# A change to a kernel

A Trainium2 kernel in raw Bass. Each change is traced through the code before it is run; then its result is given, and at the end why.

## The inputs

From the reference program:

~~~python
kernel_name = 'mk_prb_d1_jaxref_r8_f0dc4b'
~~~

The reference program's inputs, by name, type and shape:

~~~text
L0_attn_x: float32 [16, 256, 128]
L0_attn_in_proj_w: float32 [384, 128]
L0_attn_in_proj_b: float32 [384]
L0_attn_out_w: float32 [128, 128]
L0_attn_out_b: float32 [128]
L0_ffn_router_w: float32 [4, 128, 4]
L0_ffn_router_b: float32 [4, 4]
L0_ffn_ln_g: float32 [4, 4, 128]
L0_ffn_ln_b: float32 [4, 4, 128]
L0_ffn_w1: float32 [4, 4, 128, 512]
L0_ffn_b1: float32 [4, 4, 512]
L0_ffn_w2: float32 [4, 4, 512, 128]
L0_ffn_b2: float32 [4, 4, 128]
~~~

## The kernel

This version passes the check below. Parts that the changes do not touch are left out, as marked.

~~~python
import concourse.bass as bass
from concourse import mybir
from contextlib import ExitStack
def attention_and_experts_kernel(
    nc: bass.Bass,
    x_dram: bass.AP,
    in_proj_w: bass.AP,
    in_proj_b: bass.AP,
    out_w: bass.AP,
    out_b: bass.AP,
    router_w: bass.AP,
    router_b: bass.AP,
# ... lines 13 to 19 left out
):
# ... lines 21 to 26 left out
    B, S, D = x_dram.shape
    P = 128
    TB = S // P
    NT = B * TB
    L, E, _, F = w1_dram.shape
    FC = F // P
    GT = 4
    NG = NT // GT
    GN = GT * P
    EPS = 1e-5
# ... lines 37 to 39 left out
    SEL = TOP + 1
    CH = 4
    HC = NH // CH
    QC = HC * TOP
    SCALE = float(HD) ** -0.5
    HIGH = 0xFFFFF000
    K_TOP = 2
    LX = 2
    NX = LX * NG
    x_v = x_dram.rearrange("b (t p) h -> p (b t) h", p=P)
    out_v = out_dram.rearrange("b (t p) h -> p (b t) h", p=P)
    ctx = ExitStack()
    with ctx:
        def sb(name, shape, dt=fp32):
            return ctx.enter_context(nc.sbuf_tensor(name, shape, dt))
        def sem(name):
            return ctx.enter_context(nc.semaphore(name))
        x_in = sb("x_in", [P, NT, D])
        xn_all = sb("xn_all", [P, NT, D])
        state = sb("state", [P, NT, D])
        raw = sb("raw", [P, L * E * 2 * F])
        raw_v = raw[:].rearrange("p (l w e f) -> p l w e f", w=2, e=E, f=F)
        w1_raw = raw_v[:, :, 0]
        w2_raw = raw_v[:, :, 1]
        w1_hi = sb("w1_hi", [P, E, F], fp32r)
        w1_lo = sb("w1_lo", [P, E, F], fp32r)
        w1_gs = [sb(f"w1_g{i}", [P, F]) for i in range(2)]
        w2 = sb("w2", [P, E, FC, D])
        NB1 = L * E * FC
        COL_G, COL_B, COL_B1, COL_QKV = 0, L * E, 2 * L * E, 2 * L * E + NB1
# ... lines 70 to 76 stand in the diff
        rw_hi = sb("rw_hi", [P, LE1], fp32r)
        rw_lo = sb("rw_lo", [P, LE1], fp32r)
        rb = sb("rb", [P, LE1])
        rw_sum = sb("rw_sum", [P, LE1])
        b2 = sb("b2", [E, L + 1, D])
        proj = sb("proj", [P, 4, D])
# ... lines 83 to 88 stand in the diff
        slot = sb("slot", [P, SEL])
# ... lines 90 to 96 stand in the diff
        xT_lo = [sb(f"xT_lo{i}", [P, GN], fp32r) for i in range(2)]
        hid = [sb(f"hid{i}", [P, FC, GN]) for i in range(2)]
        stats = sb("stats", [P, GT, 6])
        mv = sb("mv", [P, GT, 2])
        ve = sb("ve", [P, GT])
        sd = sb("sd", [P, GT])
# ... lines 103 to 109 left out
        place = sb("place", [P, GT, E])
        chosen = sb("chosen", [P, GT, E])
        two = sb("two", [P, GT])
# ... lines 113 to 123 stand in the diff
        lane2 = sb("lane2", [P, GT, 2])
        mean = sb("mean", [P, GT])
        dev = sb("dev", [P, GT, D])
        q0 = sb("q0", [P, GT, D])
        q_hi = sb("q_hi", [P, GT, D])
# ... lines 129 to 133 left out
        var = sb("var", [P, GT])
        sqs = [sb(f"sqs{i}", [P, GT]) for i in range(7)]
        norm2 = sb("norm2", [P, GT])
# ... lines 137 to 142 left out
        root0 = sb("root0", [P, GT])
# ... lines 144 to 159 left out
        onehotT = [carve(S) for _ in range(2)]
# ... lines 161 to 164 left out
        mx = carve(CH)
# ... lines 166 to 171 left out
        ctxT = carve(SEL)
        res = carve(D)
        meanT = [carve(SEL) for _ in range(2)]
        bank = [ctx.enter_context(nc.psum_tensor(f"bank{i}", [P, GN], fp32)) for i in range(8)]
        h_ps = [bank[0], bank[1], bank[2], bank[0]]
        y_ps = bank[3:5]
        a_ps, t_ps, m_ps = bank[5], bank[6], bank[7]
        ld_x = [sem(f"ld_x{g}") for g in range(NG)]
        ld_rows = sem("ld_rows")
        ld_w1, ld_w2 = ([sem(f"ld_w{w}_{l}") for l in range(L)] for w in (1, 2))
        ld_proj, ld_small = sem("ld_proj"), sem("ld_small")
        pool_seq = sem("pool_seq")
        pool_const = sem("pool_const")
        pool_w2 = sem("pool_w2")
        pool_bias = sem("pool_bias")
        pool_alone = sem("pool_alone")
        pool_sd0 = sem("pool_sd0")
        pool_grp = sem("pool_grp")
        pool_sd = sem("pool_sd")
# ... lines 191 to 200 stand in the diff
        dve_xhat = sem("dve_xhat")
# ... lines 202 to 206 left out
        dve_y = sem("dve_y")
        dve_square = sem("dve_square")
        dve_xn = sem("dve_xn")
        pe_setup = sem("pe_setup")
        pe_b1 = sem("pe_b1")
# ... lines 212 to 215 left out
        pe_h = [sem(f"pe_h{f}") for f in range(FC)]
        pe_y = sem("pe_y")
        act_h = [sem(f"act_h{f}") for f in range(FC)]
        act_th = sem("act_th")
        act_seq = sem("act_seq")
        act_xn0 = sem("act_xn0")
# ... lines 222 to 225 left out
        act_kv = sem("act_kv")
        dve_onehot = sem("dve_onehot")
        pe_xq = sem("pe_xq")
# ... lines 229 to 239 left out
        dve_cx = sem("dve_cx")
# ... lines 241 to 244 left out
        dve_final = sem("dve_final")
        st_out = sem("st_out")
        class Own:
# ... lines 248 to 256 left out
            def wait(self, n=None):
                n = self.n if n is None else n
                if n > 0:
                    self.eng.wait_ge(self.s, n)
            def clear(self):
# ... lines 262 to 267 stand in the diff
            def load_x(g):
                sp.dma_start(x_in[:, g * GT:(g + 1) * GT, :],
                             x_v[:, g * GT:(g + 1) * GT, :]).then_inc(ld_x[g], 16)
            load_x(0)
            sp.dma_start(rows[COL_G:COL_B, :], ln_g.rearrange("l e h -> (l e) h")).then_inc(ld_rows, 16)
            sp.dma_start(rows[COL_B:COL_B1, :], ln_b.rearrange("l e h -> (l e) h")).then_inc(ld_rows, 16)
            sp.dma_start(rows[COL_B1:COL_QKV, :],
                         b1_dram.rearrange("l e (c p) -> (l e c) p", p=P)).then_inc(ld_rows, 16)
            sp.dma_start(rows[COL_QKV:NCOL, :],
# ... lines 277 to 292 stand in the diff
            act.dma_start(rw[:, 0:L * E], router_w.rearrange("l h e -> h l e")).then_inc(ld_small, 16)
            act.dma_start(rb[:, 0:L * E],
# ... lines 295 to 318 stand in the diff
            def keep_xbT(b2_):
                act.wait_ge(pe_row, b2_)
                nc.scalar.copy(xbT[:], t_ps[:, S:2 * S]).then_inc(act_xbT, 1)
            def keep_kv(b2_, s):
                act.wait_ge(pe_kv, b2_)
                nc.scalar.activation(kT[s][:], t_ps[:, 0:S], ACT.Identity,
                                     bias=cols[:, COL_QKV + 1:COL_QKV + 2])
                nc.scalar.copy(v[s][:].rearrange("p t h -> p (t h)"), t_ps[:, S:2 * S]).then_inc(act_kv, 1)
            def keep_res(b1):
                act.wait_ge(pe_res, b1)
                nc.scalar.copy(res[0:SEL, :], a_ps[0:SEL, 0:D]).then_inc(act_res, 1)
            def exponentials(b1):
                act.wait_ge(dve_mx, b1)
                for c in range(CH):
                    ins = nc.scalar.activation(
                        prob[0:QC, c, :], (a_ps, m_ps)[c // 2][0:QC, (c % 2) * S:(c % 2 + 1) * S], ACT.Exp,
                        bias=nmx[0:QC, c:c + 1], scale=SCALE, accum_out=den[0:QC, c:c + 1])
                ins.then_inc(act_exp, 1)
# ... lines 337 to 354 stand in the diff
                            act.wait_ge(pe_y, c[e])
                        act.wait_ge(pe_h[f], c[e])
                        nc.scalar.activation(
                            hid[e % 2][:, f, :], h_ps[f][:], ACT.Gelu,
                            bias=bias_l[:, e * FC + f:e * FC + f + 1],
                        ).then_inc(act_h[f], 1)
                    if attend and e == 0:
                        keep_xbT(b2_)
                        keep_res(b1)
                    if attend and e == 1:
# ... lines 365 to 383 stand in the diff
            own = Own(pool, pool_seq)
            def select(t, compare, fill, base, pattern, mult):
                return own(nc.gpsimd.affine_select(out=t, in_=t, compare_op=compare, fill=fill, base=base,
# ... lines 387 to 392 stand in the diff
            own(nc.gpsimd.memset(mean_col[:], 1.0 / S))
            own(nc.gpsimd.memset(top_row[:], 1.0))
            own(nc.gpsimd.memset(half[:], 0.5))
            own(nc.gpsimd.memset(rw[:, L * E:], 0.0))
            own(nc.gpsimd.memset(rb[:, L * E:], 0.0))
            own(nc.gpsimd.memset(b2[:, L, :], 0.0))
            own(nc.gpsimd.iota(slot[:], pattern=[[1, SEL]], base=0, channel_multiplier=0,
# ... lines 400 to 405 stand in the diff
            own(nc.gpsimd.memset(top_row[:, TOP:SEL], 0.0))
            own.wait()
# ... lines 408 to 419 stand in the diff
                nc.gpsimd.tensor_copy(xn_all[:, bass.ds(tile, GT), :], xn[:]).then_inc(pool_xn, 1)
            def take(tile, s):
# ... lines 422 to 434 stand in the diff
                nc.gpsimd.tensor_copy(state[:, bass.ds(tile, GT), :], grp[s][:]).then_inc(pool_store, 1)
            def bring(row, s):
                nc.gpsimd.tensor_copy(xb[s][:], xn_all[:, bass.ds(row * TB, TB), :])
# ... lines 438 to 505 stand in the diff
            own = Own(dve, dve_seq)
            def wide(t, n, m=D):
                return t.unsqueeze(2).to_broadcast([P, n, m])
            def exact_variance(tile):
                xg = x_in[:, bass.ds(tile, GT), :]
# ... lines 511 to 570 left out
            def exact_remainder():
                last = [None] * GT
# ... lines 573 to 580 left out
            def exact_quotient(g1):
# ... lines 582 to 586 left out
                dve.wait_ge(dve_xn, g1)
                k = own(V.tensor_tensor(rem[:], xn[:], xn[:], ALU.mult))
                own.wait(k)
                k = own(V.tensor_reduce(win[:], rem[:].rearrange("p t (w k) -> p t w k", w=4), X, ALU.add))
                own.wait(k)
                own(V.tensor_reduce(norm2[:], win[:], X, ALU.add), dve_square)
            def exact_norm(count, tile):
                dve.wait_ge(pool_root, count)
# ... lines 595 to 602 stand in the diff
                own(V.tensor_tensor(w1_lo[:, e], w1_g[:], w1_hi[:, e].bitcast(fp32), ALU.subtract), dve_w1)
            def group_stats(s, n2):
                dve.wait_ge(pool_grp, n2)
# ... lines 606 to 612 left out
            def normalise(s, n1, n2):
                dve.wait_ge(pool_sd, n2)
                own(V.reciprocal(rsd[:], sd[:]))
                own.wait()
                if n1 is not None:
                    dve.wait_ge(pe_xT, n1)
                for t in range(GT):
                    ins = V.tensor_scalar(xhat[:, t], grp[s][:, t], mv[:, t, 0:1], rsd[:, t:t + 1],
                                          ALU.subtract, ALU.mult)
                    own(ins, dve_xhat) if t == GT - 1 else own(ins)
            def split_xT(s, n2):
                dve.wait_ge(pe_xT, n2)
                own(V.tensor_copy(xT_hi[s][:], t_ps[:]))
                own.wait()
                own(V.tensor_tensor(xT_lo[s][:], t_ps[:], xT_hi[s][:].bitcast(fp32), ALU.subtract), dve_xT)
            def rank_experts(s, n2, col):
# ... lines 629 to 693 left out
            def keep_xq(b2_, s):
                dve.wait_ge(pe_xq, b2_)
                own(V.tensor_copy(xqT[:], t_ps[:, 0:SEL]))
                own(V.tensor_copy(meanT[s][:, TOP:SEL], t_ps[:, SEL:SEL + 1]))
                own(V.tensor_copy(onehotT[s][0:SEL, :], t_ps[0:SEL, P:P + S]), dve_xq)
            def spread_q(b2_, s):
                dve.wait_ge(pe_q, b2_)
                own(V.tensor_scalar(qT[:, 0:TOP], t_ps[:, 0:TOP], cols[:, COL_QKV:COL_QKV + 1], None, ALU.add))
                own.wait()
                own(V.tensor_tensor(qbd[s][:], qT[:, 0:TOP].unsqueeze(1).to_broadcast([P, NH, TOP]),
                                    heads[:], ALU.mult), dve_qbd)
# ... lines 705 to 721 left out
            def pick_heads(b1):
# ... lines 723 to 728 left out
                own(V.tensor_scalar(ctxT[:, 0:TOP], cx[:], cols[:, COL_QKV + 2:COL_QKV + 3], None,
                                    ALU.add), dve_cx)
            def add_attention(b1, tile):
                dve.wait_ge(pe_out, b1)
# ... lines 733 to 804 stand in the diff
                    maxima(b1)
                elif s == 0:
                    exact_root(n1)
# ... lines 808 to 863 stand in the diff
            pe.wait_ge(pool_const, 1)
            pe.wait_ge(ld_rows, 64)
            T.transpose(t_ps[:, 0:NCOL], rows[0:NCOL, :], ident[0:NCOL, 0:NCOL]).then_inc(pe_setup, 1)
            pe.wait_ge(ld_small, 64)
            T.matmul(y_ps[0][:, 0:LE1], ones[:], rw[:], start=True, stop=True).then_inc(pe_setup, 1)
            pe.wait_ge(dve_setup, 1)
            def transpose_x(n2, n1, b2_=None):
                pe.wait_ge(dve_xhat, n2)
                if n1 is not None:
                    pe.wait_ge(dve_xT, n1)
                if b2_ is not None:
                    pe.wait_ge(act_kv, b2_)
# ... lines 876 to 878 left out
            def route(s, n2, n1, col, b1=None):
# ... lines 880 to 891 left out
            def transpose_comb(s, n2):
                pe.wait_ge(dve_comb, n2)
                for t in range(GT):
                    ins = T.transpose(m_ps[0:E, t * P:(t + 1) * P], comb[s][:, t], ident[:])
                ins.then_inc(pe_combT, 1)
            def second_bias(n1, l):
                pe.wait_ge(pool_const, 1)
# ... lines 899 to 905 stand in the diff
                for f in range(FC):
                    if f == 0:
                        pe.wait_ge(act_h[FC - 1], c)
                    elif f == FC - 1:
                        pe.wait_ge(act_h[0], c1)
                    else:
                        pe.wait_ge(act_h[f], c)
# ... lines 913 to 915 left out
                    T.matmul(h_ps[f][:], lo, xT_hi[s][:], start=False, stop=True).then_inc(pe_h[f], 1)
            def outputs(e, c1, c2, w):
                pe.wait_ge(dve_y, c1)
                pe.wait_ge(pool_w2, w)
# ... lines 920 to 926 left out
            def row_first(b2_, s):
                pe.wait_ge(pool_row, b2_)
                for a in range(TB):
                    T.transpose(t_ps[:, a * P:(a + 1) * P], eb[s][:, a], ident[:])
                for a in range(TB):
                    ins = T.transpose(t_ps[:, S + a * P:S + (a + 1) * P], xb[s][:, a], ident[:])
                ins.then_inc(pe_row, 1)
            def row_kv(b2_):
                pe.wait_ge(act_xbT, b2_)
                pe.wait_ge(dve_onehot, b2_)
                T.matmul(t_ps[:, 0:S], projT[:, 1], xbT[:], start=True, stop=True)
                for a in range(TB):
                    ins = T.matmul(t_ps[:, S + a * D:S + (a + 1) * D], xbT[:, a * P:(a + 1) * P],
                                   projT[:, 2], start=True, stop=True)
                ins.then_inc(pe_kv, 1)
            def row_select(s):
                for a in range(TB):
                    T.transpose(t_ps[0:SEL, (1 + a) * P:(2 + a) * P], onehot[:, a], ident[:])
                for a in range(TB):
                    T.matmul(t_ps[:, 0:SEL], xb[s][:, a], onehot[:, a], start=(a == 0), stop=(a == TB - 1))
                for a in range(TB):
                    ins = T.matmul(t_ps[:, SEL:SEL + 1], xb[s][:, a], mean_col[:], start=(a == 0), stop=(a == TB - 1))
                ins.then_inc(pe_xq, 1)
            def row_q(b2_):
                pe.wait_ge(dve_xq, b2_)
                T.matmul(t_ps[:, 0:SEL], projT[:, 0], xqT[:], start=True, stop=True).then_inc(pe_q, 1)
# ... lines 953 to 959 left out
            def transpose_prob(b1):
                pe.wait_ge(dve_prob, b1)
                for a, ps in enumerate((a_ps, m_ps)):
                    for c in range(CH):
                        ins = T.transpose(ps[:, c * QC:(c + 1) * QC], prob[0:QC, c, a * P:(a + 1) * P],
                                          ident[0:QC, 0:QC])
                ins.then_inc(pe_pT, 1)
            def contexts(b1, s):
# ... lines 968 to 970 left out
                T.matmul(a_ps[:, 0:NH * TOP], v[s][:, 1], pT[:, 1], start=False, stop=True).then_inc(pe_cx, 1)
            def results(b1, s):
                T.matmul(a_ps[0:SEL, 0:D], meanT[s][:], ident[:], start=True, stop=False)
                T.matmul(a_ps[0:SEL, 0:D], top_row[:], ob[:], start=False, stop=False)
                T.matmul(a_ps[0:SEL, 0:D], ctxT[:], projT[:, 3], start=False, stop=True).then_inc(pe_res, 1)
            def spread_results(b1, s):
                pe.wait_ge(act_res, b1)
                for a in range(TB):
# ... lines 979 to 996 stand in the diff
                    pe.wait_ge(dve_qbd, b1)
                    row_first(b2_, 1 - s)
                    pe.wait_ge(dve_cx, b1)
# ... lines 1000 to 1005 left out
                if attend:
                    pe.wait_ge(dve_out, b1)
                    pe.wait_ge(dve_z, n1)
                    row_scores(s)
                    row_kv(b2_)
                hidden(s, 2, c[3], c[4], w[2])
                outputs(1, c[2], c[3], w[1])
# ... lines 1013 to 1055 stand in the diff
_INS = ["L0_attn_x", "L0_attn_in_proj_w", "L0_attn_in_proj_b", "L0_attn_out_w", "L0_attn_out_b",
        "L0_ffn_router_w", "L0_ffn_router_b", "L0_ffn_ln_g", "L0_ffn_ln_b", "L0_ffn_w1", "L0_ffn_b1",
# ... lines 1058 to 1074 left out
~~~

## The check

Each version is built for the chip and then run in the instruction-level simulator with its race detector on. The run must end, and the outputs must be finite and agree with the reference within bounds. A version can fail by a data race, a semaphore race, a deadlock, NaN or inf, wrong values, a read of memory that it has not written, or a refusal by the build. The simulator fills memory that was never written with NaN and refuses most reads of bytes that still belong to an earlier tile.

## Change 1, to the kernel above

~~~diff
--- before.py
+++ after.py
@@ -70,7 +70,9 @@
         NCOL = COL_QKV + 3
         rows = sb("rows", [P, P])
         cols = sb("cols", [P, NCOL])
-        bias1 = sb("bias1", [P, NB1])
+        ln_b_diag = sb("ln_b_diag", [P, L * E, L * E])
+        bias_rows = sb("bias_rows", [L * E, F])
+        bias1 = sb("bias1", [P, L * E, FC])
         bias_l = sb("bias_l", [P, E * FC])
         LE1 = (L + 1) * E
         rw = sb("rw", [P, LE1])
@@ -83,6 +85,7 @@
         projT = sb("projT", [P, 4, D])
         ob = sb("ob", [1, D])
         ident = sb("ident", [P, P])
+        eye = sb("eye", [P, L * E, L * E])
         ones = sb("ones", [P, P])
         before4 = sb("before4", [P, E, E])
         before = sb("before", [P, TB, S])
@@ -90,7 +93,7 @@
         heads = sb("heads", [P, NH, TOP])
         mean_col = sb("mean_col", [P, 1])
         top_row = sb("top_row", [1, SEL])
-        half = sb("half", [P, NT])
+        half = sb("half", [P, GT])
         grp = [sb(f"grp{i}", [P, GT, D]) for i in range(2)]
         xhat = sb("xhat", [P, GT, D])
         xT_hi = [sb(f"xT_hi{i}", [P, GN], fp32r) for i in range(2)]
@@ -113,11 +116,12 @@
         comb = [sb(f"comb{i}", [P, GT, E]) for i in range(2)]
         combT = sb("combT", [E, GN])
         stats0 = sb("stats0", [P, GT, 6])
-        mv0 = sb("mv0", [P, NT, 2])
-        ve0 = sb("ve0", [P, NT])
-        sd0 = sb("sd0", [P, NT])
-        rsd0 = sb("rsd0", [P, NT])
-        nmean0 = sb("nmean0", [P, NT])
+        mv0 = sb("mv0", [P, GT, 2])
+        ve0 = sb("ve0", [P, GT])
+        sd0 = sb("sd0", [P, GT])
+        rsd0 = sb("rsd0", [P, GT])
+        nmean0 = sb("nmean0", [P, GT])
+        x_dev = sb("x_dev", [P, GT, D])
         lane = sb("lane", [P, GT, 16])
         lane8 = sb("lane8", [P, GT, 2, 4])
         lane4 = sb("lane4", [P, GT, 4])
@@ -191,10 +195,13 @@
         pool_root = sem("pool_root")
         pool_xn = sem("pool_xn")
         pool_store = sem("pool_store")
+        pool_out = sem("pool_out")
         dve_seq = sem("dve_seq")
         dve_setup = sem("dve_setup")
         dve_var0 = sem("dve_var0")
         dve_rsd0 = sem("dve_rsd0")
+        dve_diag = sem("dve_diag")
+        dve_brow = sem("dve_brow")
         dve_b1 = sem("dve_b1")
         dve_w1 = sem("dve_w1")
         dve_var = sem("dve_var")
@@ -262,6 +269,11 @@
                 self.wait()
                 self.eng.sem_clear(self.s)
                 self.n = 0
+        def load_w2(eng, l):
+            eng.dma_start(w2_raw[:, l].rearrange("p e (c h) -> p e c h", h=D),
+                          w2_dram[l].rearrange("e (c p) h -> p e c h", p=P)).then_inc(ld_w2[l], 16)
+        def snap(eng, x):
+            return x if isinstance(x, int) else eng.snap(x)
         block = ctx.enter_context(nc.Block())
         @block.sync
         def _(sp):
@@ -277,16 +289,24 @@
                          in_proj_b.rearrange("(c p) -> c p", p=P)).then_inc(ld_rows, 16)
             def load_w1(l):
                 sp.dma_start(w1_raw[:, l], w1_dram[l].rearrange("e p f -> p e f")).then_inc(ld_w1[l], 16)
+            load_x(1)
             load_w1(0)
-            for g in range(1, NG):
+            for g in range(2, NG):
                 load_x(g)
+            sp.dma_start(proj[:, 0:3, :], in_proj_w.rearrange("(c p) h -> p c h", p=P)).then_inc(ld_proj, 16)
+            sp.dma_start(proj[:, 3, :], out_w).then_inc(ld_proj, 16)
             for l in range(1, L):
                 load_w1(l)
-            for g in range(NG):
-                sp.wait_ge(dve_final, g + 1)
-                sp.dma_start(out_v[:, g * GT:(g + 1) * GT, :],
-                             x_in[:, g * GT:(g + 1) * GT, :]).then_inc(st_out, 16)
-            sp.wait_ge(st_out, 16 * NG)
+            for l in range(1, L):
+                load_w2(sp, l)
+            with sp.Fori(0, NG - 1) as g:
+                sp.wait_ge(pool_out, sp.snap(g + 1))
+                sp.dma_start(out_v[:, bass.ds(g * GT, GT), :], x_in[:, bass.ds(g * GT, GT), :]).then_inc(st_out, 16)
+            for t in range(GT):
+                tile = (NG - 1) * GT + t
+                sp.wait_ge(dve_final, t + 1)
+                sp.dma_start(out_v[:, tile, :], x_in[:, tile, :]).then_inc(st_out, 16)
+            sp.wait_ge(st_out, 16 * (NG - 1 + GT))
         @block.scalar
         def _(act):
             own = Own(act, act_seq)
@@ -295,24 +315,20 @@
                           router_b.rearrange("l e -> (l e)").partition_broadcast(P)).then_inc(ld_small, 16)
             act.dma_start(b2[:, 0:L, :], b2_dram.rearrange("l e h -> e l h")).then_inc(ld_small, 16)
             act.dma_start(ob[:], out_b.unsqueeze(0)).then_inc(ld_small, 16)
-            def load_w2(l):
-                act.dma_start(w2_raw[:, l].rearrange("p e (c h) -> p e c h", h=D),
-                              w2_dram[l].rearrange("e (c p) h -> p e c h", p=P)).then_inc(ld_w2[l], 16)
-            load_w2(0)
-            act.dma_start(proj[:, 0:3, :], in_proj_w.rearrange("(c p) h -> p c h", p=P)).then_inc(ld_proj, 16)
-            act.dma_start(proj[:, 3, :], out_w).then_inc(ld_proj, 16)
-            for l in range(1, L):
-                load_w2(l)
+            load_w2(act, 0)
             for f in range(FC):
                 act.sem_inc(act_h[f], 1)
-            def first_norm(g):
-                tiles = range(g * GT, (g + 1) * GT)
-                for t in tiles:
-                    own(nc.scalar.activation(state[:, t], x_in[:, t], ACT.Identity, bias=nmean0[:, t:t + 1]))
-                own.wait()
-                for t in tiles:
-                    ins = nc.scalar.activation(state[:, t], state[:, t], ACT.Identity, scale=rsd0[:, t:t + 1])
-                    own(ins, act_xn0) if t == tiles[-1] else own(ins)
+            def first_norm(g1, tile):
+                act.wait_ge(dve_rsd0, g1)
+                xs = x_in[:, bass.ds(tile, GT), :]
+                for t in range(GT):
+                    own(nc.scalar.activation(x_dev[:, t], xs[:, t], ACT.Identity, bias=nmean0[:, t:t + 1]))
+                own.wait()
+                for t in range(GT):
+                    ins = nc.scalar.activation(state[:, bass.ds(tile, GT), :][:, t], x_dev[:, t], ACT.Identity,
+                                               scale=rsd0[:, t:t + 1])
+                    own(ins, act_xn0) if t == GT - 1 else own(ins)
+                own.n = own.n
             def weigh(n2):
                 act.wait_ge(dve_arg, n2)
                 nc.scalar.activation(th[:], arg[:], ACT.Tanh).then_inc(act_th, 1)
@@ -337,18 +353,13 @@
             def keep_pT(b1):
                 act.wait_ge(pe_pT, b1)
                 nc.scalar.copy(pT[:, 1, :], m_ps[:, 0:NH * TOP]).then_inc(act_pT, 1)
-            def layers(first, last, attend):
-                with act.Fori(first, last) as l:
-                    act.wait_ge(pool_bias, nc.scalar.snap(l + 1))
-                    with act.Fori(0, NG // 2) as i:
-                        for s in range(2):
-                            step(l, i, s, attend)
-            def step(l, i, s, attend):
+            def step(l, i, s, last):
                 n = l * NG + i * 2 + s
-                c = [nc.scalar.snap(n * E + k) for k in range(1, E + 1)]
-                n2 = nc.scalar.snap(n + 2)
-                if attend:
-                    b1, b2_ = nc.scalar.snap(n - (NX - 1)), nc.scalar.snap(n - (NX - 2))
+                attend = l >= LX
+                c = [snap(act, n * E + k) for k in range(1, E + 1)]
+                n2 = snap(act, n + 2)
+                if attend:
+                    b1, b2_ = snap(act, n - (NX - 1)), snap(act, n - (NX - 2))
                 for e in range(E):
                     for f in range(FC):
                         if f == 0:
@@ -365,19 +376,27 @@
                         keep_kv(b2_, 1 - s)
                     if attend and e == 2:
                         exponentials(b1)
+                    if l == 0 and not last and e == 1:
+                        first_norm(snap(act, n + 3), snap(act, n * GT + 2 * GT))
                 if attend:
                     keep_pT(b1)
                 weigh(n2)
-            act.wait_ge(dve_rsd0, 1)
-            first_norm(0)
+            first_norm(1, 0)
             weigh(1)
-            act.wait_ge(dve_rsd0, 2)
-            for g in range(1, NG):
-                first_norm(g)
-            layers(0, LX, False)
-            keep_xbT(1)
-            keep_kv(1, 0)
-            layers(LX, L, True)
+            first_norm(2, GT)
+            for l in range(L):
+                act.wait_ge(pool_bias, l + 1)
+                own.clear()
+                with act.Fori(0, NG // 2 - 1) as i:
+                    for s in range(2):
+                        step(l, i, s, last=False)
+                        if l == 0:
+                            own.clear()
+                for s in range(2):
+                    step(l, NG // 2 - 1, s, last=True)
+                    if l == LX - 1 and s == 1:
+                        keep_xbT(1)
+                        keep_kv(1, 0)
             keep_res(B + 1)
         @block.gpsimd
         def _(pool):
@@ -387,6 +406,7 @@
                                                    pattern=pattern, channel_multiplier=mult))
             own(nc.gpsimd.memset(ident[:], 0.0))
             own(nc.gpsimd.memset(ones[:], 1.0))
+            own(nc.gpsimd.memset(eye[:], 1.0))
             own(nc.gpsimd.memset(before4[:], 0.0))
             own(nc.gpsimd.memset(before[:], 0.0))
             own(nc.gpsimd.memset(heads[:], 1.0))
@@ -400,6 +420,7 @@
                                allow_small_or_imprecise_dtypes=True))
             own.wait()
             select(ident[:], ALU.not_equal, 1.0, 0, [[-1, P]], 1)
+            select(eye[:], ALU.is_equal, 0.0, 0, [[1, L * E], [-1, L * E]], 0)
             select(before4[:], ALU.is_ge, 1.0, 0, [[-1, E], [1, E]], 0)
             select(before[:], ALU.is_ge, 1.0, 0, [[-P, TB], [1, S]], -1)
             select(heads[:], ALU.is_ge, 0.0, 0, [[-HD, NH], [0, TOP]], 1)
@@ -408,12 +429,13 @@
             select(heads[:], ALU.is_ge, 0.0, HD - 1, [[HD, NH], [0, TOP]], -1)
             own.wait()
             pool.sem_inc(pool_const, 1)
-            def first_sd(g0, g1):
-                cols_ = slice(g0 * GT, g1 * GT)
-                nc.gpsimd.tensor_tensor(sd0[:, cols_], ve0[:, cols_], half[:, cols_], ALU.pow).then_inc(pool_sd0, 1)
+            def first_sd(g1):
+                pool.wait_ge(dve_setup, 1)
+                pool.wait_ge(dve_var0, g1)
+                nc.gpsimd.tensor_tensor(sd0[:], ve0[:], half[:], ALU.pow).then_inc(pool_sd0, 1)
             def exact_root(square, count):
                 pool.wait_ge(dve_square, count)
-                nc.gpsimd.tensor_tensor(root0[:], square[:], half[:, 0:GT], ALU.pow).then_inc(pool_root, 1)
+                nc.gpsimd.tensor_tensor(root0[:], square[:], half[:], ALU.pow).then_inc(pool_root, 1)
             def keep_xn(g1, tile):
                 pool.wait_ge(dve_setup, 1)
                 pool.wait_ge(dve_xn, g1)
@@ -422,13 +444,22 @@
                 nc.gpsimd.tensor_copy(grp[s][:], state[:, bass.ds(tile, GT), :]).then_inc(pool_grp, 1)
             def deviation(n2):
                 pool.wait_ge(dve_var, n2)
-                nc.gpsimd.tensor_tensor(sd[:], ve[:], half[:, 0:GT], ALU.pow).then_inc(pool_sd, 1)
+                nc.gpsimd.tensor_tensor(sd[:], ve[:], half[:], ALU.pow).then_inc(pool_sd, 1)
             def place_w2(l, e):
-                nc.gpsimd.tensor_copy(w2[:, e].rearrange("p c h -> p (c h)"),
-                                      w2_raw[:, bass.ds(l, 1), e].rearrange("p o f -> p (o f)")
-                                      ).then_inc(pool_w2, 1)
+                if l > 0:
+                    pool.wait_ge(pe_y, (l * NG - 1) * E + e + 3)
+                pool.wait_ge(ld_w2[l], 16)
+                nc.gpsimd.tensor_copy(w2[:, e].rearrange("p c h -> p (c h)"), w2_raw[:, l, e]).then_inc(pool_w2, 1)
             def place_bias(l):
-                nc.gpsimd.tensor_copy(bias_l[:], bias1[:, bass.ds(l * (E * FC), E * FC)]).then_inc(pool_bias, 1)
+                pool.wait_ge(act_h[FC - 1], l * NG * E + 1)
+                pool.wait_ge(dve_b1, 1 if l == 0 else 2)
+                nc.gpsimd.tensor_copy(bias_l[:], bias1[:, l * E:(l + 1) * E].rearrange("p e c -> p (e c)")
+                                      ).then_inc(pool_bias, 1)
+            def output(c6, tile, s):
+                pool.wait_ge(dve_y, c6)
+                pool.sem_inc(pool_alone, 1)
+                xs = x_in[:, bass.ds(tile, GT), :]
+                nc.gpsimd.tensor_tensor(xs, xs, grp[s][:], ALU.add).then_inc(pool_out, 1)
             def store(c6, tile, s):
                 pool.wait_ge(dve_y, c6)
                 pool.sem_inc(pool_alone, 1)
@@ -438,68 +469,62 @@
                 nc.gpsimd.tensor_copy(ecol[s][:], norm[:, bass.ds(row * TB, TB)])
                 nc.gpsimd.tensor_copy(
                     eb[s][:], norm[:, bass.ds(row * TB, TB)].unsqueeze(2).to_broadcast([P, TB, P])).then_inc(pool_row, 1)
-            def step(l, i, s, attend):
+            def step(l, i, s, last):
                 n = l * NG + i * 2 + s
-                n1 = nc.gpsimd.snap(n + 1)
-                n2 = nc.gpsimd.snap(n + 2)
-                c6 = nc.gpsimd.snap(n * E + (E + 2))
+                n1, n2 = snap(pool, n + 1), snap(pool, n + 2)
+                c6 = snap(pool, n * E + (E + 2))
+                end = last and s == 1
                 pool.wait_ge(dve_setup, 1)
-                pool.wait_ge(pool_store, n1)
-                take(nc.gpsimd.snap(((i * 2 + (s + 1)) % NG) * GT), 1 - s)
+                if l < L - 1 or (not last and s == 0):
+                    pool.wait_ge(pool_store, snap(pool, n + 1) if l < L - 1 else NG * (L - 1) + 1)
+                if l == L - 1:
+                    pool.wait_ge(pool_out, snap(pool, i * 2 + s)) if (last or s == 1) else None
+                if l == 0 and not last:
+                    pool.wait_ge(act_xn0, n2)
+                take(snap(pool, ((i * 2 + (s + 1)) % NG) * GT), 1 - s)
                 deviation(n2)
-                if attend:
-                    row = nc.gpsimd.snap((n - (NX - 2)) % B)
+                if l == 0 and not last:
+                    first_sd(snap(pool, n + 3))
+                if l >= LX:
                     pool.wait_ge(dve_setup, 1)
-                    pool.wait_ge(pe_xq, nc.gpsimd.snap(n - (NX - 1)))
-                    bring(row, s)
+                    pool.wait_ge(pe_xq, snap(pool, n - (NX - 1)))
+                    bring(snap(pool, (n - (NX - 2)) % B), s)
+                elif s == 0:
+                    exact_root(var, n1)
                 else:
-                    g1 = nc.gpsimd.snap(l * (NG // 2) + (i + 1))
-                    if s == 0:
-                        exact_root(var, nc.gpsimd.snap(l * NG + (i * 2 + 1)))
-                    else:
-                        keep_xn(g1, nc.gpsimd.snap(l * (NG // 2 * GT) + i * GT))
-                        exact_root(norm2, n1)
-                store(c6, nc.gpsimd.snap((i * 2 + s) * GT), s)
-            def place_layer(l):
-                pool.wait_ge(dve_setup, 1)
-                pool.wait_ge(act_h[FC - 1], nc.gpsimd.snap(l * (NG * E) + 1))
-                pool.wait_ge(dve_b1, 2)
-                place_bias(l)
-                for e in range(E):
-                    pool.wait_ge(dve_setup, 1)
-                    pool.wait_ge(pe_y, nc.gpsimd.snap(l * (NG * E) + (e - E + 3)))
-                    place_w2(l, e)
-            def layers(first, last, attend):
-                with pool.Fori(first, last) as l:
-                    if first > 0:
-                        place_layer(l)
-                    with pool.Fori(0, NG // 2) as i:
-                        for s in range(2):
-                            step(l, i, s, attend)
-            pool.wait_ge(dve_var0, 1)
-            first_sd(0, 1)
+                    keep_xn(snap(pool, l * (NG // 2) + (i + 1)), snap(pool, l * (NG // 2 * GT) + i * GT))
+                    exact_root(norm2, n1)
+                if end and l < L - 1:
+                    for e in range(E - 1):
+                        place_w2(l + 1, e)
+                if l < L - 1:
+                    store(c6, snap(pool, (i * 2 + s) * GT), s)
+                elif not end:
+                    output(c6, snap(pool, (i * 2 + s) * GT), s)
+                if end and l < L - 1:
+                    place_bias(l + 1)
+                    place_w2(l + 1, E - 1)
+            first_sd(1)
             pool.wait_ge(act_xn0, 1)
             take(0, 0)
             deviation(1)
-            pool.wait_ge(dve_var0, 2)
-            first_sd(1, NG)
-            pool.wait_ge(ld_w2[0], 16)
+            first_sd(2)
             for e in range(E):
                 place_w2(0, e)
-            pool.wait_ge(dve_b1, 1)
             place_bias(0)
             pool.sem_inc(pool_store, 1)
-            pool.wait_ge(act_xn0, NG)
-            layers(0, 1, False)
-            for l in range(1, L):
-                pool.wait_ge(ld_w2[l], 16)
-            layers(1, LX, False)
-            pool.wait_ge(pool_w2, LX * E)
-            pool.wait_ge(pool_xn, NG)
-            pool.wait_ge(dve_cx, 1)
-            for s in range(2):
-                bring(s, s)
-            layers(LX, L, True)
+            for l in range(L):
+                if l == LX:
+                    pool.wait_ge(pool_w2, LX * E)
+                    pool.wait_ge(pool_xn, NG)
+                    pool.wait_ge(dve_cx, 1)
+                    for s in range(2):
+                        bring(s, s)
+                with pool.Fori(0, NG // 2 - 1) as i:
+                    for s in range(2):
+                        step(l, i, s, last=False)
+                for s in range(2):
+                    step(l, NG // 2 - 1, s, last=True)
         @block.vector
         def _(dve):
             V = nc.vector
@@ -595,8 +620,8 @@
                 exact_sqrt(norm[:, bass.ds(tile, GT)], norm2[:], root0[:], [t[:] for t in sqs])
             def place_w1(l, e):
                 w1_g = w1_gs[e % 2]
-                own(V.tensor_scalar(w1_g[:], w1_raw[:, bass.ds(l, 1), e].rearrange("p o f -> p (o f)"),
-                                    cols[:, bass.ds(l * E + (COL_G + e), 1)], None, ALU.mult))
+                own(V.tensor_scalar(w1_g[:], w1_raw[:, l, e], cols[:, COL_G + l * E + e:COL_G + l * E + e + 1],
+                                    None, ALU.mult))
                 own.wait()
                 own(V.tensor_copy(w1_hi[:, e], w1_g[:]))
                 own.wait()
@@ -733,72 +758,78 @@
                 own(V.tensor_tensor(x_in[:, bass.ds(tile, TB), :],
                                     a_ps[:, 0:TB * D].rearrange("p (t h) -> p t h", h=D),
                                     x_in[:, bass.ds(tile, TB), :], ALU.add), dve_out)
-            def first_stats(g):
-                dve.wait_ge(ld_x[g], 16)
-                own.wait()
-                for t in range(GT):
-                    own(V.bn_stats(stats0[:, t], x_in[:, g * GT + t]))
-                own.wait()
-                for t in range(GT):
-                    own(V.bn_aggr(mv0[:, g * GT + t], stats0[:, t]))
-            def first_variance(g0, g1):
-                own.wait()
-                own(V.tensor_scalar(ve0[:, g0 * GT:g1 * GT], mv0[:, g0 * GT:g1 * GT, 1], EPS, None, ALU.add),
-                    dve_var0)
-            def first_deviation(g0, g1):
-                own(V.tensor_scalar(nmean0[:, g0 * GT:g1 * GT], mv0[:, g0 * GT:g1 * GT, 0], -1.0, None, ALU.mult))
-                own.wait()
-                own(V.reciprocal(rsd0[:, g0 * GT:g1 * GT], sd0[:, g0 * GT:g1 * GT]), dve_rsd0)
-            first_stats(0)
-            first_variance(0, 1)
+            def first_variance(g1, tile):
+                xs = x_in[:, bass.ds(tile, GT), :]
+                for t in range(GT):
+                    own(V.bn_stats(stats0[:, t], xs[:, t]))
+                own.wait()
+                for t in range(GT):
+                    own(V.bn_aggr(mv0[:, t], stats0[:, t]))
+                own.wait()
+                own(V.tensor_scalar(ve0[:], mv0[:, :, 1], EPS, None, ALU.add), dve_var0)
+            def first_deviation(g1):
+                own(V.tensor_scalar(nmean0[:], mv0[:, :, 0], -1.0, None, ALU.mult))
+                own.wait()
+                dve.wait_ge(pool_sd0, g1)
+                own(V.reciprocal(rsd0[:], sd0[:]), dve_rsd0)
+            def first_biases(m0, m1, count):
+                dve.wait_ge(pe_b1, count)
+                own(V.tensor_copy(bias_rows[0:m1, :], a_ps[0:m1, :]), dve_brow)
+                dve.wait_ge(pe_b1, count + 1)
+                own(V.tensor_tensor(bias1[:, m0:m1], a_ps[:, 0:FC * m1].rearrange("p (c m) -> p m c", m=m1)[:, m0:m1],
+                                    cols[:, COL_B1 + m0 * FC:COL_B1 + m1 * FC].rearrange("p (m c) -> p m c", c=FC),
+                                    ALU.add), dve_b1)
+            dve.wait_ge(ld_x[0], 16)
+            first_variance(1, 0)
             dve.wait_ge(pe_setup, 1)
             own(V.tensor_copy(cols[:], t_ps[:, 0:NCOL]))
-            dve.wait_ge(pool_sd0, 1)
-            first_deviation(0, 1)
+            first_deviation(1)
             dve.wait_ge(pe_setup, 2)
             own(V.tensor_copy(rw_sum[:], y_ps[0][:, 0:LE1]))
             own(V.tensor_copy(rw_hi[:], rw[:]))
             own.wait()
+            own(V.tensor_tensor(ln_b_diag[:], cols[:, COL_B:COL_B1].unsqueeze(2).to_broadcast([P, L * E, L * E]),
+                                eye[:], ALU.mult), dve_diag)
             own(V.tensor_tensor(rw_lo[:], rw[:], rw_hi[:].bitcast(fp32), ALU.subtract), dve_setup)
+            dve.wait_ge(ld_x[1], 16)
+            first_variance(2, GT)
             group_stats(0, 1)
+            first_deviation(2)
+            normalise(0, None, 1)
             dve.wait_ge(ld_w1[0], 16)
             place_w1(0, 0)
-            normalise(0, None, 1)
-            for g in range(1, NG):
-                first_stats(g)
-                if g == 2:
-                    split_xT(0, 1)
-            first_variance(1, NG)
+            split_xT(0, 1)
+            place_w1(0, 1)
             rank_experts(0, 1, 0)
-            place_w1(0, 1)
+            first_biases(0, E, 1)
             combine(0, 1)
-            dve.wait_ge(pool_sd0, 2)
-            first_deviation(1, NG)
-            dve.wait_ge(pe_b1, 1)
-            own(V.tensor_tensor(bias1[:, 0:E * FC], a_ps[:, 0:E * FC], cols[:, COL_B1:COL_B1 + E * FC], ALU.add),
-                dve_b1)
             for e in range(2, E):
                 place_w1(0, e)
-            dve.wait_ge(pe_setup, 3)
-            own(V.tensor_copy(projT[:].rearrange("p c h -> p (c h)"), a_ps[:]))
-            own.wait()
+            for g in range(2, NG):
+                dve.wait_ge(ld_x[g], 16)
             dve.sem_inc(dve_y, 2)
-            def step(l, i, s, attend):
+            def step(l, i, s, last):
                 n = l * NG + i * 2 + s
-                c = {k: V.snap(n * E + k) for k in range(3, E + 3)}
-                n1, n2 = V.snap(n + 1), V.snap(n + 2)
-                g_tile = l * (NG // 2 * GT) + i * GT
-                if attend:
-                    b1, b2_ = V.snap(n - (NX - 1)), V.snap(n - (NX - 2))
+                c = {k: snap(V, n * E + k) for k in range(3, E + 3)}
+                n1, n2 = snap(V, n + 1), snap(V, n + 2)
+                g_tile = snap(V, l * (NG // 2 * GT) + i * GT)
+                attend = l >= LX
+                place = last and s == 1 and l < L - 1
+                if l == 0 and not last:
+                    first_variance(None, snap(V, n * GT + 2 * GT))
+                if attend:
+                    b1, b2_ = snap(V, n - (NX - 1)), snap(V, n - (NX - 2))
                 keep_combT(n1)
                 if attend:
                     rank_tokens(b2_, 1 - s)
                 add_z(s, n1)
                 if attend:
-                    add_attention(b1, V.snap(((n - (NX - B + 1)) % B) * TB))
+                    add_attention(b1, snap(V, ((n - (NX - B + 1)) % B) * TB))
+                if l == 0 and not last:
+                    first_deviation(snap(V, n + 3))
                 group_stats(1 - s, n2)
                 if not attend and s == 0:
-                    exact_variance(V.snap(g_tile))
+                    exact_variance(g_tile)
                 add_y(s, 0, c[3])
                 normalise(1 - s, n1, n2)
                 if attend:
@@ -808,56 +839,60 @@
                 else:
                     exact_remainder()
                 add_y(s, 1, c[4])
+                if place:
+                    place_w1(l + 1, 0)
                 split_xT(1 - s, n2)
                 if attend:
                     probabilities(b1)
                 elif s == 1:
-                    exact_quotient(V.snap(l * (NG // 2) + (i + 1)))
-                if attend:
+                    exact_quotient(snap(V, l * (NG // 2) + (i + 1)))
+                if attend:
+                    keep_xq(b2_, 1 - s)
                     keep_pT(b1)
-                    keep_xq(b2_, 1 - s)
                 add_y(s, 2, c[5])
-                rank_experts(1 - s, n2, V.snap(((n + 1) // NG) * E))
+                if place:
+                    place_w1(l + 1, 1)
+                rank_experts(1 - s, n2, snap(V, ((n + 1) // NG) * E))
                 if attend:
                     spread_q(b2_, 1 - s)
                     pick_heads(b1)
                 combine(1 - s, n2)
                 if not attend and s == 1:
-                    exact_norm(n1, V.snap(g_tile))
+                    exact_norm(n1, g_tile)
                 add_y(s, 3, c[6])
+                if place:
+                    for e in range(2, E):
+                        place_w1(l + 1, e)
                 own.clear()
-            def layers(first, last, attend):
-                own.clear()
-                with dve.Fori(first, last) as l:
-                    if first > 0:
-                        for e in range(E):
-                            place_w1(l, e)
-                        own.clear()
-                    with dve.Fori(0, NG // 2) as i:
-                        for s in range(2):
-                            step(l, i, s, attend)
-            layers(0, 1, False)
-            dve.wait_ge(pe_b1, 2)
-            own(V.tensor_tensor(bias1[:, E * FC:], a_ps[:, 0:NB1 - E * FC], cols[:, COL_B1 + E * FC:COL_QKV],
-                                ALU.add), dve_b1)
-            for l in range(1, L):
-                dve.wait_ge(ld_w1[l], 16)
-            layers(1, LX, False)
-            dve.wait_ge(pool_w2, LX * E)
-            for t in (onehotT[1], meanT[0], meanT[1], mx):
-                own(V.memset(t[:], 0.0))
-            own(V.memset(ctxT[:], 0.0), dve_cx)
-            dve.wait_ge(dve_cx, 1)
-            rank_tokens(1, 0)
-            keep_xq(1, 0)
-            spread_q(1, 0)
-            layers(LX, L, True)
+            own.clear()
+            for l in range(L):
+                if l == LX:
+                    dve.wait_ge(pool_w2, LX * E)
+                    for t in (onehotT[1], meanT[0], meanT[1], mx):
+                        own(V.memset(t[:], 0.0))
+                    own(V.memset(ctxT[:], 0.0), dve_cx)
+                    dve.wait_ge(dve_cx, 1)
+                    rank_tokens(1, 0)
+                    keep_xq(1, 0)
+                    spread_q(1, 0)
+                    own.clear()
+                with dve.Fori(0, NG // 2 - 1) as i:
+                    for s in range(2):
+                        step(l, i, s, last=False)
+                if l == 0:
+                    first_biases(E, L * E, 3)
+                if l == 1:
+                    dve.wait_ge(pe_setup, 3)
+                    own(V.tensor_copy(projT[:].rearrange("p c h -> p (c h)"), a_ps[:]))
+                for s in range(2):
+                    if l < L - 1:
+                        dve.wait_ge(ld_w1[l + 1], 16)
+                    step(l, NG // 2 - 1, s, last=True)
             add_attention(B + 1, (B - 1) * TB)
             dve.wait_ge(dve_out, B + 1)
-            dve.wait_ge(pool_store, NX * L // LX + 1)
-            for g in range(NG):
-                own(V.tensor_tensor(x_in[:, g * GT:(g + 1) * GT, :], x_in[:, g * GT:(g + 1) * GT, :],
-                                    state[:, g * GT:(g + 1) * GT, :], ALU.add), dve_final)
+            for t in range(GT):
+                tile = (NG - 1) * GT + t
+                own(V.tensor_tensor(x_in[:, tile, :], x_in[:, tile, :], grp[1][:, t], ALU.add), dve_final)
         @block.tensor
         def _(pe):
             T = nc.tensor
@@ -899,7 +934,7 @@
                 pe.wait_ge(dve_combT, n1)
                 for t in range(GT):
                     ins = T.matmul(m_ps[:, t * D:(t + 1) * D], combT[:, t * P:(t + 1) * P],
-                                   b2[:, bass.ds(l, 1), :].rearrange("e o h -> e (o h)"), start=True, stop=True)
+                                   b2[:, l, :], start=True, stop=True)
                 ins.then_inc(pe_z, 1)
             def hidden(s, e, c, c1, w):
                 pe.wait_ge(dve_w1, w)
@@ -979,18 +1014,24 @@
                     ins = T.matmul(a_ps[:, a * D:(a + 1) * D], onehotT[s][0:SEL, a * P:(a + 1) * P],
                                    res[0:SEL, :], start=True, stop=True)
                 ins.then_inc(pe_out, 1)
-            def first_biases(ms):
-                for j, m in enumerate(ms):
-                    for f in range(FC):
-                        ins = T.matmul(a_ps[:, j * FC + f:j * FC + f + 1], w1_raw[:, m // E, m % E, f * P:(f + 1) * P],
-                                       cols[:, COL_B + m:COL_B + m + 1], start=True, stop=True)
+            def first_biases(m0, m1, count):
+                for m in range(m0, m1):
+                    ins = T.matmul(a_ps[0:m1, :], ln_b_diag[:, m, 0:m1], w1_raw[:, m // E, m % E],
+                                   start=(m == m0), stop=(m == m1 - 1))
                 ins.then_inc(pe_b1, 1)
-            def step(l, i, s, w, attend):
+                pe.wait_ge(dve_brow, count)
+                for f in range(FC):
+                    ins = T.transpose(a_ps[:, f * m1:(f + 1) * m1], bias_rows[0:m1, f * P:(f + 1) * P],
+                                      ident[0:m1, 0:m1])
+                ins.then_inc(pe_b1, 1)
+            def step(l, i, s):
                 n = l * NG + i * 2 + s
-                c = {k: T.snap(n * E + k) for k in range(1, E + 2)}
-                n1, n2 = T.snap(n + 1), T.snap(n + 2)
-                if attend:
-                    b1, b2_ = T.snap(n - (NX - 1)), T.snap(n - (NX - 2))
+                attend = l >= LX
+                w = [l * E + (e + 1) for e in range(E)]
+                c = {k: snap(T, n * E + k) for k in range(1, E + 2)}
+                n1, n2 = snap(T, n + 1), snap(T, n + 2)
+                if attend:
+                    b1, b2_ = snap(T, n - (NX - 1)), snap(T, n - (NX - 2))
                 hidden(s, 0, c[1], c[2], w[0])
                 transpose_comb(s, n1)
                 if attend:
@@ -1013,43 +1054,44 @@
                 transpose_x(n2, n1, b2_ if attend else None)
                 hidden(s, 3, c[4], c[5], w[3])
                 if attend:
-                    transpose_prob(b1)
                     pe.wait_ge(dve_xT, n2)
                     row_select(1 - s)
+                    transpose_prob(b1)
                 outputs(2, c[3], c[4], w[2])
-                route(1 - s, n2, n1, T.snap(((n + 1) // NG) * E), b1 if attend else None)
+                route(1 - s, n2, n1, snap(T, ((n + 1) // NG) * E), b1 if attend else None)
                 if attend:
                     row_q(b2_)
                     contexts(b1, s)
                 outputs(3, c[4], c[5], w[3])
-            def layers(first, last, attend):
-                with pe.Fori(first, last) as l:
-                    w = [T.snap(l * E + (e + 1)) for e in range(E)]
-                    with pe.Fori(0, NG // 2) as i:
-                        for s in range(2):
-                            step(l, i, s, w, attend)
             transpose_x(1, None)
             pe.wait_ge(ld_w1[0], 16)
-            first_biases(range(E))
+            pe.wait_ge(dve_diag, 1)
+            first_biases(0, E, 1)
             route(0, 1, None, 0)
-            pe.wait_ge(ld_proj, 32)
-            pe.wait_ge(dve_b1, 1)
-            for c in range(4):
-                ins = T.transpose(a_ps[:, c * D:(c + 1) * D], proj[:, c, :], ident[:])
-            ins.then_inc(pe_setup, 1)
             pe.sem_inc(pe_y, 2)
-            pe.wait_ge(dve_w1, E)
-            layers(0, 1, False)
-            for l in range(1, L):
-                pe.wait_ge(ld_w1[l], 16)
-            first_biases(range(E, L * E))
-            layers(1, LX, False)
-            row_first(1, 0)
-            row_kv(1)
-            pe.wait_ge(act_kv, 1)
-            row_select(0)
-            row_q(1)
-            layers(LX, L, True)
+            for l in range(L):
+                if l == LX:
+                    row_first(1, 0)
+                    row_kv(1)
+                    pe.wait_ge(act_kv, 1)
+                    row_select(0)
+                    row_q(1)
+                with pe.Fori(0, NG // 2 - 1) as i:
+                    for s in range(2):
+                        step(l, i, s)
+                if l == 0:
+                    for m in range(1, L):
+                        pe.wait_ge(ld_w1[m], 16)
+                    pe.wait_ge(dve_b1, 1)
+                    first_biases(E, L * E, 2)
+                for s in range(2):
+                    step(l, NG // 2 - 1, s)
+                if l == 0:
+                    pe.wait_ge(ld_proj, 32)
+                    pe.wait_ge(dve_b1, 2)
+                    for c in range(4):
+                        ins = T.transpose(a_ps[:, c * D:(c + 1) * D], proj[:, c, :], ident[:])
+                    ins.then_inc(pe_setup, 1)
             pe.wait_ge(dve_cx, B + 1)
             results(B + 1, 1)
             spread_results(B + 1, 1)
~~~

### Trace

1. Hunks in the diff's order.
- Buffers: `ln_b_diag`, `bias_rows`, `eye`, `x_dev` are new. `bias1` becomes [P, L*E, FC]. `half`, `mv0`, `ve0`, `sd0`, `rsd0`, `nmean0` shrink from NT to GT columns.
- Semaphores: `pool_out`, `dve_diag` and `dve_brow` are new. `load_w2` moves out and `snap` is a Python helper.
- SP: load order changes; output stores move into a loop on `pool_out`, with a tail on `dve_final`.
- ACT: `first_norm(g1, tile)` goes through `x_dev`; the layer loop is unrolled in Python, with the last two steps of each layer peeled off.
- Pool: `eye` memset and select; `first_sd`, `place_w2`, `place_bias` and `step` are rewritten, and `output` is new.
- DVE: `first_variance` and `first_deviation` are rewritten, and `first_biases` is new; the prologue is reordered; `keep_xq` moves before `keep_pT`.
- PE: `first_biases` becomes a matmul chain into `a_ps`, a wait on `dve_brow`, then transposes into `a_ps`; prologue and loops are reordered.

2. `eye`. Memset to 1.0, then `select(eye[:], ALU.is_equal, 0.0, 0, [[1, L * E], [-1, L * E]], 0)` keeps entries where i - j = 0, so each partition holds an identity. `own.wait()` stands between the memsets and the selects, and `pool_const` follows another. PE waits for `pool_const` before producing `pe_setup`, on which DVE waits before it reads `eye`. This read is ordered.

3. `ln_b_diag`. It is computed from `cols` and `eye` after `own.wait()`, and increments `dve_diag`. PE waits `pe.wait_ge(dve_diag, 1)` before reading it. For expert m, `ln_b_diag[:, m, 0:m1]` is nonzero only in column m, so the chain with `start=(m == m0)` accumulates row m of the product in `a_ps[m, :]`. Shapes are K=P, m1 output partitions and F columns, where `a_ps[0:m1, :]` has GN = 512 columns. The following copy to `bias_rows[0:m1, :]`, which has F columns, requires F = 512, consistent with the one-bank limit. The arithmetic is sensible.

4. Smaller statistics buffers. Does the second group overwrite `mv0` or `nmean0` too early? DVE order is `first_variance(1, 0)`, copy of `cols`, `first_deviation(1)`, later `first_variance(2, GT)`, `group_stats(0, 1)`, `first_deviation(2)`. `first_deviation(1)` reads the first `mv0` before its overwrite. ACT reads `nmean0` and `rsd0` in `first_norm(1, 0)`; it ends in `act_xn0`, Pool's `take(0, 0)` follows that, and `group_stats` waits `pool_grp` 1. So `first_deviation(2)` comes after those reads. Pool's `first_sd(2)` waits `dve_var0` 2, later on DVE than the reciprocal reading the first `sd0`.

5. Counts of the bias handshake. PE's first call raises `pe_b1` to 1, waits for `dve_brow` 1, then raises `pe_b1` to 2. DVE's `first_biases(0, E, 1)` waits `pe_b1` 1, copies into `bias_rows` with `dve_brow` -> 1, waits `pe_b1` 2, then adds into `bias1` with `dve_b1` -> 1. The second call uses 3 and 4 against `dve_brow` 2. The counts agree. Previously PE's routine only produced `pe_b1`; now it contains a wait on DVE.

6. Where do the two sides stand in their queues? PE's prologue is:
- `transpose_x(1, None)`
- `pe.wait_ge(ld_w1[0], 16)`, `pe.wait_ge(dve_diag, 1)`
- `first_biases(0, E, 1)`, which contains `pe.wait_ge(dve_brow, 1)`
- `route(0, 1, None, 0)`

DVE's prologue from the same point is:
- `normalise(0, None, 1)`, `place_w1(0, 0)`, `split_xT(0, 1)`, `place_w1(0, 1)`
- `rank_experts(0, 1, 0)`
- `first_biases(0, E, 1)`, the only source of `dve_brow` -> 1
- `combine(0, 1)`

Run it. `dve_xhat` reaches 1, PE transposes, `split_xT` is satisfied. PE runs the E matmuls, `pe_b1` = 1, and stops on `dve_brow` >= 1 with `dve_brow` = 0. DVE finishes `place_w1(0, 1)` and enters `rank_experts(0, 1, 0)`.

7. Does `rank_experts` need `route`? Its body is left out. It ranks experts, and the only PE step given the router column and the same group number is `route(s, n2, n1, col)`. In the steady loop PE's `route(1 - s, n2, ...)` is paired with DVE's `rank_experts(1 - s, n2, ...)`, with the same column expression. Ranking group 0 needs its router products, produced by TensorE into PSUM; a correct passing kernel must make DVE wait for that matmul. In the old order this cost nothing: `first_biases(range(E))` on PE ran without waiting for DVE and went on to `route`.

Now DVE waits for `route(0, 1, ...)`, which stands behind PE's wait for `dve_brow`, which is raised only after `rank_experts` on DVE. That is a cycle.

8. Can another increment break it? `dve_brow` is raised only by the DVE copy in `first_biases`. A wait in an engine's instruction stream holds what follows it; the Trainium skill's PE reordering is limited to pulling LDWEIGHTS ahead of in-flight MATMULs, so `route` cannot pass this wait. Pool stops in `place_bias(0)` on `dve_b1`. ACT stops at `weigh(1)` on `dve_arg`, which depends on the ranking chain. SP waits on `pool_out`. No engine can raise `dve_brow`.

9. Remaining places.
- SP's loop covers NG - 1 groups, and the tail adds GT stores: 16 * (NG - 1 + GT) matches `st_out`.
- `place_w2(l + 1, e)` is gated by `ld_w2` and `pe_y`.
- `keep_xq` before `keep_pT` on DVE matches PE's `row_select` before `transpose_prob`.
- The final group's add uses `grp[1]`, the last step's s = 1.

These come after the stall and do not decide the result.

10. Weighing. The cycle lies in the prologue and is independent of timing: PE waits for `dve_brow`, DVE waits for `route`. Nothing found earlier is unordered or illegal. The only unseen link is the wait inside `rank_experts`, which its data need strongly implies. The forecast is a deadlock in the prologue.

Verdict before the run: it deadlocks (chance of passing: 4 in 100).

### Result

The version deadlocked.

~~~text
DeadlockException: Deadlock detected!
simulate(): machine quiescent with 29 timeline(s) still parked — deadlock:
  core 0 I-1159: parked on SemWait { wait: SyncWait { sync_type: semaphore, id: 132, ant_name: Some("dve_setup"), wait_mode: sem_ge_imm, wait_value: Some(1), wait_reg: None }, receive_overhead_ns: 8 }
  core 0 I-117: parked on SemWait { wait: SyncWait { sync_type: semaphore, id: 134, ant_name: Some("dve_rsd0"), wait_mode: sem_ge_imm, wait_value: Some(1), wait_reg: None }, receive_overhead_ns: 8 }
  core 0 I-1738: parked on SemWait { wait: SyncWait { sync_type: semaphore, id: 124, ant_name: Some("pool_sd0"), wait_mode: sem_ge_imm, wait_value: Some(1), wait_reg: None }, receive_overhead_ns: 7 }
[cut]
~~~

## Trying a fix

The cut message shows `dve_setup` >= 1, `dve_rsd0` >= 1 and `pool_sd0` >= 1 parked. Pool's `first_sd(1)` begins with the added `pool.wait_ge(dve_setup, 1)`; DVE waits for `pool_sd0` in `first_deviation(1)`, ahead of its `dve_setup` increment, and ACT's `first_norm(1, 0)` waits behind it. Removing that wait suffices: `dve_var0` already orders `ve0`. Two more crossings lie behind. DVE runs `rank_experts(0, 1, 0)`, which likely waits for `route`, before raising `dve_brow`, for which PE stops ahead of `route`; the bias handshake must come first on DVE. In layer 0's loop, DVE's `first_deviation` needs Pool's `first_sd`, queued behind `deviation(n2)`, whose `dve_var` likely comes from the later `group_stats`. Moving `first_deviation` behind `group_stats` restores the prologue's order.

~~~diff
--- before.py
+++ after.py
@@ -431,5 +431,4 @@
             pool.sem_inc(pool_const, 1)
             def first_sd(g1):
-                pool.wait_ge(dve_setup, 1)
                 pool.wait_ge(dve_var0, g1)
                 nc.gpsimd.tensor_tensor(sd0[:], ve0[:], half[:], ALU.pow).then_inc(pool_sd0, 1)
@@ -801,6 +800,6 @@
             split_xT(0, 1)
             place_w1(0, 1)
+            first_biases(0, E, 1)
             rank_experts(0, 1, 0)
-            first_biases(0, E, 1)
             combine(0, 1)
             for e in range(2, E):
@@ -826,7 +825,7 @@
                 if attend:
                     add_attention(b1, snap(V, ((n - (NX - B + 1)) % B) * TB))
+                group_stats(1 - s, n2)
                 if l == 0 and not last:
                     first_deviation(snap(V, n + 3))
-                group_stats(1 - s, n2)
                 if not attend and s == 0:
                     exact_variance(g_tile)
~~~

Pool can now raise `pool_sd0` from `dve_var0` alone, DVE answers PE's bias handshake before it ranks, and in layer 0 Pool's `deviation` and `first_sd` match DVE's order. All counts stay the same. `nmean0` and `rsd0` are rewritten later than before, which adds no hazard against ACT. The risks are the left-out bodies and a race that the deadlock hid, such as `take` rewriting `grp` after `output` in the last layer. A pass is somewhat likelier than not. Chance of passing: 64 in 100.

The patched version failed with a data race.

~~~text
RaceCondition: Single-core race (core 0)
WRITE(grp1) without proper synchronization with prior op READ(grp1) which is Pool instruction #193, but this WRITE is only synchronized with Pool instructions through #189.
Prior Instruction I-1687 :  PL TensorTensor out=[dt.float32@x_in_set:R[Pool_tmp_1688][[4096, 128], [1, 512]]] in=[dt.float32@x_in_set:R[Pool_tmp_1688][[4096, 128], [1, 512]], dt.float32@grp1_set:[[512, 128], [1, 512]]] op=AluOpType.add  update:S[pool_out]++1
Current Instruction I-1588 :  PL TensorCopy out=[dt.float32@grp1_set:[[512, 128], [1, 512]]] in=[dt.float32@state_set:R[Pool_tmp_1599][[4096, 128], [1, 512]]]  update:S[pool_grp]++1
~~~

### A second try, on top of the first

The deadlock is gone; a race that it hid now shows. The message names I-1687, Pool's read of `grp1` in `output`, and I-1588, the copy in `take(..., 1 - s)` that writes `grp1`. With `grp1` as target, `take` runs at s = 0 and the preceding `output` was the s = 1 step. The changed line waits for `pool_out` only under `(last or s == 1)`. At s = 0 inside the loop only the constant `pool_store` count is awaited, which cannot cover any `output`: the write is ordered through Pool #189, the read is #193. Earlier, `pool_store` rose with n and covered every step. Step i * 2 + s follows exactly that many outputs, so waiting for that count unconditionally supplies the order; the `pool_store` wait must stay for `grp1`, which the previous layer's last `store` reads.

~~~diff
--- before.py
+++ after.py
@@ -478,5 +478,5 @@
                     pool.wait_ge(pool_store, snap(pool, n + 1) if l < L - 1 else NG * (L - 1) + 1)
                 if l == L - 1:
-                    pool.wait_ge(pool_out, snap(pool, i * 2 + s)) if (last or s == 1) else None
+                    pool.wait_ge(pool_out, snap(pool, i * 2 + s))
                 if l == 0 and not last:
                     pool.wait_ge(act_xn0, n2)
~~~

Each `take` in the last layer now waits for all outputs issued before it, so no `grp` buffer is rewritten under a read. At i = 0 and s = 0 the count is zero and passes at once, and the `pool_store` wait there covers the previous layer's read. No deadlock can come of it, since those outputs stand earlier in Pool's queue. The remaining risk lies in the tail: DVE's final adds on `grp[1]`, ordered through `dve_out`, and the numbers. Chance of passing: 82 in 100.

The patched version passed the check.

The passing run confirms that the startup deadlock and the `grp1` race are gone; the patched version was not run on a chip. It cures both and keeps the change's structure. The two DVE moves rest on guesses at left-out bodies. No run tested them, or the removal of the `dve_setup` wait, alone, so the first try's "suffices" is borne out only for the reported cycle. The patch gives up ranking ahead of the bias handshake and `first_deviation` ahead of `group_stats`; Pool's `take` now waits for the earlier `output` calls at every last-layer step after the first.

## Why change 1 failed

Rule, from the code and the message: a wait must not precede, on its own queue, the work that leads to the increment it awaits. Before the change `first_sd` had no wait of its own, and the prologue's wait just before its first call was on `dve_var0`.

Second rule, from the race: a buffer may be rewritten only once its last read is ordered before the write, and the check does not accept Pool's queue order alone as that order. The per-step `pool_store` count gave that cover before the change.

A chip would hang too on the first fault: the semaphores form the cycle, and the Trainium skill's hang page names an unsatisfiable set of semaphore waits as a usual cause. The `grp1` race is the check's report: both instructions cover the same 128 partitions, and by the Trainium skill's GPSIMD page a core finishes its share of one Pool instruction before it starts the next, so wrong data on a chip does not follow from it. Neither was run there.

The trace in hindsight. The forecast was right, but by a wrong cause. Steps 6 to 8 and 10 decided it with the `dve_brow` cycle, which this run never reached.

Step 6, "`dve_xhat` reaches 1" and "`pe_b1` = 1": both stay 0, since DVE parks in `first_deviation(1)` and PE cannot pass `pe.wait_ge(dve_setup, 1)`. For the same reason DVE never "finishes `place_w1(0, 1)` and enters `rank_experts(0, 1, 0)`". Step 8, "Pool stops in `place_bias(0)`": it parks in `first_sd(1)`. "ACT stops at `weigh(1)`": it parks on `dve_rsd0` 1. Step 10, "PE waits for `dve_brow`, DVE waits for `route`": PE is stopped earlier, on `dve_setup`, and DVE on `pool_sd0`.

Step 4 examined `first_sd` but named only its `dve_var0` wait. Step 7 rested on the left-out body of `rank_experts`; the runs do not settle it, since the patched version swaps that order together with the other hunks. Step 9 passed over the conditional `pool_out` wait in Pool's `step`, which the second run showed to be a race.

To carry over. When a wait is added inside a helper, take every call of it, the prologue's too, find the increment it awaits there, and check that nothing which must come before that increment waits, directly or through another engine, for work queued behind the new wait; start from each engine's first wait. When a wait is replaced, check each buffer that the old one protected, in every step.
